# A change to a kernel

A Trainium2 kernel in raw Bass. Each change is traced through the code before it is run; then its result is given, and at the end why.

## The inputs

The reference program's inputs, by name, type and shape:

~~~text
x: float32 [1, 2048, 256]
ctx_768: float32 [1, 1601, 192]
g_xattn: float32 [1]
g_ffn: float32 [1]
L0_xattn_Wq: float32 [256, 256]
L0_xattn_bq: float32 [256]
L0_xattn_Wk: float32 [256, 192]
L0_xattn_bk: float32 [256]
L0_xattn_Wv: float32 [256, 192]
L0_xattn_bv: float32 [256]
L0_xattn_Wo: float32 [256, 256]
L0_xattn_bo: float32 [256]
L0_ffn_clip_x: float32 [1]
L0_ffn_clip_down: float32 [1]
L0_ffn_w_gate: float32 [704, 256]
L0_ffn_w_up: float32 [704, 256]
L0_ffn_w_down: float32 [256, 704]
~~~

## The kernel

This version passes the check below. Parts that the changes do not touch are left out, as marked.

~~~python
from contextlib import ExitStack
import numpy as np
import concourse.bass as bass
from concourse import mybir
F32 = mybir.dt.float32
BF16 = mybir.dt.bfloat16
ALU = mybir.AluOpType
ACT = mybir.ActivationFunctionType
AX = mybir.AxisListType
I32 = mybir.dt.int32
RMAX = bass.bass_isa.ReduceOp.max
P = 128
NQ, D = 2048, 256
NK, DC = 1601, 192
HEADS, HD = 16, 16
SCALE = 1.0 / float(np.sqrt(HD))
FF = 704
EPS = 1e-5
QMAX = 127.0
MAGIC = 1.5 * 2.0 ** 23
TOK = NQ // P
QB = 512
NB = NQ // QB
GH = 4
NG = HEADS // GH
KT = -(-NK // P)
KLAST = NK - (KT - 1) * P
TERMS = 6
SHIFT = TERMS * HD
QROWS = SHIFT + 3
K_PART = [2, 1, 0, 1, 0, 0]
Q_RUNS = [3, 2, 1]
PSLOTS = 4
ROOT_GUESS = 1597463007.0
WARM, WARM_LOAD, WARM_X, WARM_H = 14, 54, 44, 48
LAG = 2
PRING = 4
HALVES = D // P
CC = DC // 2
KCH = [(0, 401), (401, 400), (801, 400), (1201, 400)]
IT = -(-FF // P)
ILAST = FF - (IT - 1) * P
QT = QB // P
TILES = GH * QT
MAIN = NK // 512
TAIL0 = MAIN * 512
CHUNKS = [([i], r) for i in range(TILES) for r in range(MAIN)]
CHUNKS += [(list(range(a, b)), MAIN) for a, b in ((0, 6), (6, 11), (11, TILES))]
NCH = len(CHUNKS)
EARLY = 24
SOON = 7
MXR, SCR = 4, 3
def chunk_plan():
    plan = []
    for s in range(KT):
        who, s, n, total, first = (1, s, SOON, NCH - EARLY, EARLY) if s < SOON else (2, s - SOON, KT - SOON, EARLY, 0)
        plan.append([(who, first + c) for c in range(total * s // n, total * (s + 1) // n)])
    return plan
PLAN = chunk_plan()
def extra_plan():
    plan = {}
    for t in range(12):
        plan.setdefault((2, SOON + t) if t < KT - SOON else (3, t - KT + SOON), []).append(("o", t))
    for k in range(8 + 6):
        plan.setdefault((3, 4 + 8 * k // 14), []).append(("w", k))
    plan[3, 11].append(("d", 0))
    plan[3, KT - 1] = [("p", q) for q in range(4)]
    return plan
EXTRA = extra_plan()
EXTRAS = [e for at in sorted(EXTRA) for e in EXTRA[at]]
LASTP = EXTRAS.index(("p", 0))
def score_bank(g, i):
    return (i + g) % SCR
def score_back(g, i):
    return {0: 1, 1: 4, 2: 4}.get(i, SCR) if g == 0 else SCR
def rows(kt):
    return P if kt < KT - 1 else KLAST
def irows(i):
    return P if i < IT - 1 else ILAST
def build(nc, x, ctxT, WqT, WkT, WvT, WoP, bq, bk, bv, bo, wg, wu, wd, g_x, g_f, clip_x, clip_d, out):
    with ExitStack() as ctx:
        sb = lambda name, shape, dt=F32: ctx.enter_context(nc.sbuf_tensor(name, shape, dt))
        sem = lambda name: ctx.enter_context(nc.semaphore(name))
        x_sb = sb("x_sb", [P, TOK, D])
        KSf = sb("KSf", [P, HEADS * NK // 2])
        KS = KSf[:, :].bitcast(BF16).rearrange("p (h n) -> p h n", h=HEADS)
        QS = sb("QS", [P, NG, GH, QB], BF16)
        V = sb("V", [P, KT, HEADS, 2 * HD])
        probs = sb("probs", [P, PRING, GH, QB])
        big = sb("big", [P, 4 * NQ])
        OT = big[:, 0:2 * NQ].rearrange("p (a n) -> p a n", a=2)
        OdT = big[:, 2 * NQ:2 * NQ + 2 * QB].rearrange("p (a n) -> p a n", a=2)
        xn = sb("xn", [P, TOK, D])
        ident = sb("ident", [P, P])
        identb = sb("identb", [P, P], BF16)
# ... lines 96 to 98 left out
        bk_sb = sb("bk_sb", [P, HALVES])
        mx = sb("mx", [P, 2, TILES, MAIN + 1])
        hmx = sb("hmx", [P, 32])
        nm = sb("nm", [P, 32])
        nmT = sb("nmT", [P, 32])
        nmr = sb("nmr", [P, 32])
        nparts = sb("nparts", [P, 3, 32], BF16)
        U = sb("U", [P, 2, QB])
        UT = sb("UT", [P, QB])
        rs = sb("rs", [P, QB // 32])
        R = sb("R", [P, QB])
        stats = sb("stats", [P, TOK, 6])
        mv = sb("mv", [P, TOK, 2])
        std = sb("std", [P, TOK])
        root = sb("root", [P, 3, TOK])
        far = sb("far", [P, 3, TOK])
        rstd = sb("rstd", [P, TOK])
        eps_sb = sb("eps_sb", [P, 1])
        magic = sb("magic", [P, 1])
        unmagic = sb("unmagic", [P, 1])
        scal = sb("scal", [P, 24])
        w_f = xn[:, 0:IT, :]
        wint = xn[:].rearrange("p t d -> p (t d)")[:, IT * D:IT * D + 3 * IT * D // 2].bitcast(BF16).rearrange(
            "p (w i d) -> p w i d", w=3, i=IT)
        wsc = sb("wsc", [P, 3, IT])
        winv = sb("winv", [P, 3, IT])
        PS = ctx.enter_context(nc.psum_tensor("PS", [P, 8, 512], F32))
        pw = probs[:].rearrange("p a b n -> p (a b n)")
        pf = pw[:, 0:2048].rearrange("p (s n) -> p s n", s=PSLOTS)
        pres = pw[:, 2048:4096].rearrange("p (s n) -> p s n", s=PSLOTS)
        parts = pw[:, 4096:7168].bitcast(BF16).rearrange("p (s k n) -> p s k n", s=PSLOTS, k=3)
        wq_sb = pw[:, 7168:7680].rearrange("p (a m) -> p a m", a=HALVES)
        wka, wkb = pw[0:CC, 7680:7936], pw[0:CC, 7936:8192]
        ctxa, ctxb = big[0:CC, 4096:4096 + NK], big[0:CC + 1, 5700:5700 + NK]
        wva, wvb = big[0:CC, 7302:7558], big[0:CC + 1, 7558:7814]
        ctxx = V[:].rearrange("p a b c -> p (a b c)")
        xn2 = lambda n: (big[:, 4 * NQ - 12 * D + 4 * D * n:4 * NQ - 8 * D + 4 * D * n].rearrange("p (t d) -> p t d", t=4) if n < 3
                         else xn[:, 12:16, :])
        xnT = OT
        hid = KSf[:, 0:IT * NQ].rearrange("p (i n) -> p i n", i=IT)
# ... lines 139 to 142 left out
        wdT = qs[:, 2 * HALVES * FF:2 * HALVES * FF + IT * D].rearrange("p (i d) -> p i d", i=IT)
        qsf = qs[:, 2 * HALVES * FF + IT * D:3 * GH * QB].bitcast(F32)
        hq = big[:, 0:IT * NQ // 2].bitcast(BF16).rearrange("p (i n) -> p i n", i=IT)
        upb = ctxx[:, 4 * QB:8 * QB].rearrange("p (r n) -> p r n", r=4)
        silu = ctxx[:, 0:4 * QB].rearrange("p (r n) -> p r n", r=4)
        diag = qsf[:, 0:D].rearrange("p (a n) -> p a n", a=2)
        ones = qsf[:, D:D + P]
        wrow = qsf[:, D + P:2 * D + P]
        (TGX, TGF, CX, CD, AMAX, AALL, SX, INVX, HMAX, HALL, SH, INVH, SIGX, SIGD, EX, ED, DUMMY) = range(17)
        col = lambda c: scal[:, c:c + 1]
        q_scr = nc.dram_tensor("q_scr", [HEADS, 3, HD, NQ], BF16, kind="Internal").ap()
        k_scr = nc.dram_tensor("k_scr", [3, HEADS, HD, NK], BF16, kind="Internal").ap()
        m_scr = nc.dram_tensor("m_scr", [3, GH * QB], BF16, kind="Internal").ap()
        x_in = [sem(f"x_in{i}") for i in range(4)]
        ctx_in, wk_in, wq_in, bq_in, wv_in = (sem("ctx_in"), sem("wk_in"), sem("wq_in"), sem("bq_in"), sem("wv_in"))
        wo_in, small_in = (sem("wo_in"), sem("small_in"))
        consts = sem("consts")
        stat_ch, st2, far_ch, u_ch, nm_ch = (sem("stat_ch"), sem("st2"), sem("far_ch"), sem("u_ch"), sem("nm_ch"))
        var_ready, std_ready, rstd_ready, xn_ready = (sem("var_ready"), sem("std_ready"), sem("rstd_ready"), sem("xn_ready"))
        mm_done, evac = (sem("mm_done"), sem("evac"))
        parts_out = [sem(f"parts_out{i}") for i in range(PSLOTS)]
        res_done, mid_cast, parts_done = (sem("res_done"), sem("mid_cast"), sem("parts_done"))
        k_in = [sem(f"k_in{i}") for i in range(NG)]
        q_in = [sem(f"q_in{i}") for i in range(NG)]
        ones_in = sem("ones_in")
        mx_scores, mx_reduced, nparts_ready, m_out, shift_in = (sem("mx_scores"), sem("mx_reduced"), sem("nparts_ready"), sem("m_out"), sem("shift_in"))
        scores, exp_done, probs_free = (sem("scores"), sem("exp_done"), sem("probs_free"))
        u_ready, r_ready, u_free, odd_moved, odd_free = (sem("u_ready"), sem("r_ready"), sem("u_free"), sem("odd_moved"), sem("odd_free"))
        tanh_ready, sig_ready, bias_ch, bias_done = (sem("tanh_ready"), sem("sig_ready"), sem("bias_ch"), sem("bias_done"))
        wload, wmax, wq_ch, wint_ready, diag_ready = (sem("wload"), sem("wmax"), sem("wq_ch"), sem("wint_ready"), sem("diag_ready"))
        extra_mm, extra_done = (sem("extra_mm"), sem("extra_done"))
        o_mm, x2_ready, var2, std2, xn2_ready = (sem("o_mm"), sem("x2_ready"), sem("var2"), sem("std2"), sem("xn2_ready"))
        scales_ready = sem("scales_ready")
        amax_ready, amax_all, sc_ready, f_u, f_xq = (sem("amax_ready"), sem("amax_all"), sem("sc_ready"), sem("f_u"), sem("f_xq"))
        tr_mm, turned_act, turned_dve = (sem("tr_mm"), sem("turned_act"), sem("turned_dve"))
        gu_mm, silu_ready, up_ready, h_pool, h_ready = (sem("gu_mm"), sem("silu_ready"), sem("up_ready"), sem("h_pool"), sem("h_ready"))
        table_in = sem("table_in")
        hmax_ready, hmax_all, sch_ready, hu_ready, hp_ready = (sem("hmax_ready"), sem("hmax_all"), sem("sch_ready"), sem("hu_ready"), sem("hp_ready"))
        hl_ready, hq_ready = (sem("hl_ready"), sem("hq_ready"))
        d_mm, y_tmp, y_ready, y_last, stored = (sem("d_mm"), sem("y_tmp"), sem("y_ready"), sem("y_last"), sem("stored"))
        START = [("k", 0, 0), ("t", 0, 0), ("t", 1, 0), ("k", 0, 1), ("q", 0, 0), ("k", 0, 2), ("k", 0, 3)]
        FIRST = len(START)
        LATER = [("q", 1, 0)] + [("k", 1, c) for c in range(4)]
        for n in range(1, NB):
            LATER += [("t", 0, n), ("t", 1, n), ("q", 0, n), ("q", 1, n)]
        VALUES = [("v", kt, 0) for kt in range(KT)]
        START += LATER + VALUES
        SB = 4
        HOST = 5
        at = {e: i for i, e in enumerate(START)}
        PARTED = [e for e in START if e[0] in "kq"]
# ... lines 194 to 196 left out
        LENT, LOWERED = 3, 2
        OWN = 2
        POOLED = [k for k in range(NB * IT - 2) if k % 3 != 2]
        pooled = lambda k: sum(i <= k for i in POOLED)
        direct = lambda k: k + 1 - pooled(k)
        def tile_read(eng, k):
            if k in POOLED:
                eng.wait_ge(up_ready, pooled(k))
            else:
                eng.wait_ge(h_ready, direct(k))
        def tile_formed(eng, k):
            if k in POOLED:
                eng.wait_ge(h_pool, pooled(k))
            else:
                eng.wait_ge(h_ready, direct(k))
# ... lines 212 to 214 left out
        def _(sp):
            for n in range(4):
                if n == 1:
                    sp.dma_start(ctxa[:, :], ctxT[0:CC, :]).then_inc(ctx_in, 16)
                    sp.dma_start(ctxb[0:CC, :], ctxT[CC:DC, :]).then_inc(ctx_in, 16)
                    sp.dma_start(wq_sb[:, :, :], WqT.rearrange("(a p) m -> p a m", p=P)).then_inc(wq_in, 16)
                sp.dma_start(x_sb[:, 4 * n:4 * n + 4, :], x[512 * n:512 * n + 512, :].rearrange("(t p) d -> p t d", p=P)).then_inc(x_in[n], 16)
            sp.dma_start(wva[:, :], WvT[0:CC, :]).then_inc(wv_in, 16)
            sp.dma_start(wvb[0:CC, :], WvT[CC:DC, :]).then_inc(wv_in, 16)
# ... lines 224 to 228 left out
            sp.wait_ge(consts, 5)
            sp.dma_start(KS[SHIFT:QROWS, 1:HEADS, :], KS[SHIFT:QROWS, 0:1, :].to_broadcast([3, HEADS - 1, NK])).then_inc(ones_in, 16)
            def parts_to_dram(i, ps=range(3)):
                kind, m, c = PARTED[i]
                w = width(PARTED[i])
                if kind == "k":
                    if 2 in ps:
                        sp.wait_ge(parts_done, i + 1)
                        dst = k_scr.rearrange("s h d n -> (h d) s n")[P * m:P * m + P, :, KCH[c][0]:KCH[c][0] + w]
                        sp.dma_start(dst, parts[:, i % PSLOTS, :, 0:w]).then_inc(parts_out[i % PSLOTS], 16)
                    return
                for p in ps:
                    sp.wait_ge((evac, mid_cast, parts_done)[p], (at[PARTED[i]] if p == 0 else i) + 1)
                    sp.dma_start(q_scr[8 * m:8 * m + 8, p, :, QB * c:QB * c + w], parts[:, i % PSLOTS, p, 0:w]).then_inc(parts_out[i % PSLOTS], 16)
            def all_in_dram(n, first=0):
                for r in range(PSLOTS):
                    last = max([i for i in range(first, n) if i % PSLOTS == r], default=None)
                    if last is not None:
                        sp.wait_ge(parts_out[r], stored_by(r, last + 1))
            def load_k(g):
                for t in range(TERMS):
                    sp.dma_start(KS[HD * t:HD * t + HD, GH * g:GH * g + GH, :],
                                 k_scr[K_PART[t], GH * g:GH * g + GH].rearrange("h d n -> d h n")).then_inc(k_in[g], 16)
            def load_q(b, g):
                r0 = 0
                for n in Q_RUNS:
                    sp.dma_start(QS[r0:r0 + HD * n, g, :, :],
                                 q_scr[GH * g:GH * g + GH, 0:n, :, bass.ds(b * QB, QB)].rearrange("h s d n -> (s d) h n")).then_inc(q_in[g], 16)
                    r0 += HD * n
            def shift(b, g):
                n = group(b, g)
                sp.wait_ge(nparts_ready, n + 1)
                for a in range(4):
                    sp.dma_start(m_scr.rearrange("s (c a r) -> a c s r", c=16, a=4)[a], nparts[32 * a:32 * a + 16, :, :]).then_inc(m_out, 16)
                sp.wait_ge(m_out, 64 * n + 64)
                sp.dma_start(QS[SHIFT:SHIFT + 3, g, :, :], m_scr.rearrange("s (h n) -> s h n", h=GH)).then_inc(shift_in, 16)
                sp.wait_ge(shift_in, 16 * n + 16)
            q0 = part_at[("q", 0, 0)]
            for i in range(HOST):
                parts_to_dram(i)
            all_in_dram(q0 + 1, q0)
            load_q(0, 0)
            all_in_dram(HOST)
            load_k(0)
            load_q(0, 1)
            load_k(1)
            for i in range(HOST, len(PARTED)):
                parts_to_dram(i)
            shift(0, 0)
            all_in_dram(len(PARTED))
            for g in (2, 3):
                load_q(0, g)
                load_k(g)
            def body(b, last):
                for g in range(NG):
                    if not (last and g == NG - 1):
                        shift(b + (g + 1) // NG, (g + 1) % NG)
                    if not last:
                        sp.wait_ge(scores, 52 * group(b, g) + 52)
                        load_q(b + 1, g)
                    if g % 2 and not (last and g == NG - 1):
                        sp.wait_ge(u_free, group(b, g) + 3)
                        for j in range(GH):
                            sp.dma_start(OT[32 * j + HD:32 * j + 2 * HD, g // 2, bass.ds(b * QB, QB)],
                                         OdT[32 * j:32 * j + HD, g // 2, :]).then_inc(odd_moved, 16)
                        sp.wait_ge(odd_moved, 64 * (2 * b + g // 2) + 64)
                        sp.sem_inc(odd_free, 1)
# ... lines 296 to 298 left out
            for t in range(TOK):
                if t < TOK - 4:
                    sp.wait_ge(y_ready, t + 1)
                else:
                    sp.wait_ge(y_last, t - TOK + 5)
                sp.dma_start(out[P * t:P * t + P, :], xn[:, t, :]).then_inc(stored, 16)
            sp.wait_ge(stored, 16 * TOK)
        @block.gpsimd
        def _(pool):
            def const(n, ins):
                ins.then_inc(consts, 1)
                pool.wait_ge(consts, n)
# ... lines 311 to 321 left out
            def low_part(i):
                w = width(PARTED[i])
                s = i % PSLOTS
                pool.wait_ge(mid_cast, i + 1)
                pool.tensor_tensor(parts[:, s, 2, 0:w], pres[:, s, 0:w], parts[:, s, 1, 0:w], ALU.subtract).then_inc(parts_done, 1)
# ... lines 327 to 334 left out
            def w_views(w):
                if w < 2:
                    return w_f, wint[:, w, :, :], IT
                flat = lambda v: v.rearrange("p a b -> p (a b)")[:, 0:2 * FF].rearrange("p (a b) -> p a b", a=2)
                return flat(w_f), flat(wint[:, w]), 2
            def load_weight(w):
                if w < 2:
                    src = (wg, wu)[w]
                    pool.dma_start(w_f[:, 0:IT - 1, :], src[0:(IT - 1) * P, :].rearrange("(i p) d -> p i d", p=P)).then_inc(wload, 16)
                    pool.dma_start(w_f[0:ILAST, IT - 1, :], src[(IT - 1) * P:FF, :]).then_inc(wload, 16)
                else:
                    pool.dma_start(w_views(w)[0], wd.rearrange("(i p) d -> p i d", p=P)).then_inc(wload, 16)
            def round_weight(w):
                wv, wi, nt = w_views(w)
                done = w * (IT + 1)
                pool.wait_ge(wmax, w + 1)
                for i in range(nt):
                    pool.tensor_scalar(wv[:, i, :], wv[:, i, :], winv[:, w, i:i + 1], MAGIC, ALU.mult, ALU.add).then_inc(wq_ch, 1)
                pool.wait_ge(wq_ch, done + nt)
                pool.tensor_scalar(wv, wv, MAGIC + QMAX, MAGIC - QMAX - 1, ALU.min, ALU.max).then_inc(wq_ch, 1)
                pool.wait_ge(wq_ch, done + nt + 1)
                pool.tensor_scalar(wi, wv, -MAGIC, 1.0, ALU.add, ALU.mult).then_inc(wint_ready, 1)
                pool.wait_ge(wint_ready, w + 1)
            pool.wait_ge(evac, at[("t", 1, NB - 1)] + 1)
            pool.wait_ge(parts_done, len(PARTED))
            const(11, pool.memset(w_f[ILAST:P, IT - 1, :], 1.0))
            load_weight(0)
            pool.wait_ge(tanh_ready, 2)
            pool.wait_ge(xn_ready, TOK)
            pool.tensor_scalar(bo_sb[:, :], bo_sb[:, :], col(TGX), 0.0, ALU.mult, ALU.add).then_inc(bias_ch, 1)
            pool.wait_ge(bias_ch, 1)
            for t in range(TOK):
                pool.tensor_tensor(x_sb[:, t, :], x_sb[:, t, :], bo_sb[:, :], ALU.add).then_inc(bias_done, 1)
            pool.wait_ge(parts_done, len(PARTED))
            round_weight(0)
            load_weight(1)
            def outputs(b, last):
                for g in range(NG):
                    n = group(b, g)
                    if last and g == NG - 1:
                        break
                    pool.wait_ge(r_ready, n + 1)
                    if g % 2:
                        pool.wait_ge(odd_free, 2 * b + g // 2 + 1)
                        dst = OdT[:, g // 2, :]
                    else:
                        dst = OT[:, g // 2, bass.ds(b * QB, QB)]
                    pool.tensor_tensor(dst, U[:, g % 2, :], R[:, :], ALU.mult).then_inc(u_free, 1)
                    if last and g == 1:
                        round_weight(1)
                        load_weight(2)
                    if last and g == 2:
                        round_weight(2)
            with pool.Fori(0, NB - 1) as b:
# ... lines 389 to 392 left out
            for k in POOLED:
                n, i = k // IT, k % IT
                r = irows(i)
                pool.wait_ge(up_ready, pooled(k))
                pool.tensor_tensor(hid[0:r, i, QB * n:QB * n + QB], silu[0:r, k % 4, :], upb[0:r, k % 4, :], ALU.mult).then_inc(h_pool, 1)
                if r < P:
                    pool.wait_ge(h_pool, pooled(k))
# ... lines 400 to 402 left out
            for n in range(1, NB):
                h = hid[:, LENT:IT - 1, QB * n:QB * n + QB]
                pool.tensor_scalar(h, h, col(INVH), MAGIC, ALU.mult, ALU.add).then_inc(hp_ready, 1)
            for t in range(TOK - 4):
                pool.wait_ge(y_tmp, t + 1)
                pool.tensor_tensor(xn[:, t, :], xn[:, t, :], x_sb[:, t, :], ALU.add).then_inc(y_ready, 1)
        @block.scalar
        def _(act):
# ... lines 411 to 414 left out
            def sqrt_var(n):
                act.wait_ge(var_ready, 4 * n + 4)
                act.activation(std[:, 4 * n:4 * n + 4], mv[:, 4 * n:4 * n + 4, 1], ACT.Sqrt, bias=eps_sb[:, 0:1]).then_inc(std_ready, 1)
            def middle(k):
                w = width(PARTED[k])
                s = k % PSLOTS
                act.wait_ge(res_done, k + 1)
                act.activation(parts[:, s, 1, 0:w], pres[:, s, 0:w], ACT.Identity).then_inc(mid_cast, 1)
            act.wait_ge(consts, 3)
            for i, e in enumerate(START):
                kind, m, c = e
                src = PS[:, i % SB, :]
                if i == 0:
                    sqrt_var(0)
                if i == FIRST:
                    for n in range(1, 4):
                        sqrt_var(n)
                    act.wait_ge(small_in, 80)
                    act.activation(col(TGX), col(TGX), ACT.Tanh).then_inc(tanh_ready, 1)
                    act.activation(col(TGF), col(TGF), ACT.Tanh).then_inc(tanh_ready, 1)
                    act.activation(scal[:, EX:EX + 2], scal[:, CX:CX + 2], ACT.Exp, scale=-1.0).then_inc(sig_ready, 1)
                act.wait_ge(mm_done, i + 1)
                if kind == "t":
                    act.activation(xnT[:, m, QB * c:QB * c + QB], src, ACT.Identity).then_inc(evac, 1)
                elif kind == "v":
                    r = rows(m)
                    act.activation(V[0:r, m, :, 0:HD], src[0:r, 0:D].rearrange("p (h d) -> p h d", h=HEADS), ACT.Identity).then_inc(evac, 1)
                else:
                    w = width(e)
                    bias = (bk_sb if kind == "k" else bq_sb)[:, m:m + 1]
                    k = part_at[e]
                    s = k % PSLOTS
                    if i == 0:
                        act.wait_ge(bq_in, 32)
                    if k >= PSLOTS:
                        act.wait_ge(parts_out[s], stored_by(s, k))
                    act.activation(parts[:, s, 0, 0:w], src[:, 0:w], ACT.Identity, bias=bias)
                    act.activation(pf[:, s, 0:w], src[:, 0:w], ACT.Identity, bias=bias).then_inc(evac, 1)
                    if k > HOST:
                        middle(k - 1)
                    if k == len(PARTED) - 1:
                        middle(k)
            def output_out(b, g):
                n = group(b, g)
                act.wait_ge(probs_free, KT * n + KT + PRING)
                act.wait_ge(u_free, n + 1)
                act.activation(U[:, g % 2, :], PS[:, SCR, :], ACT.Identity).then_inc(u_ready, 1)
            def exps(b, g, kt, between=None):
                n = group(b, g)
                r = rows(kt)
                q = KT * n + kt
                act.wait_ge(probs_free, q + 1)
                for j in range(GH):
                    if j == 2 and between:
                        output_out(*between)
                    act.wait_ge(scores, 4 * q + j + 1)
                    act.activation(probs[0:r, (KT * g + kt) % PRING, j, :], PS[0:r, score_bank(g, GH * kt + j), :], ACT.Exp, scale=SCALE).then_inc(exp_done, 1)
            for r in range(PSLOTS):
                act.wait_ge(parts_out[r], stored_by(r, len(PARTED)))
            for kt in range(LAG):
                exps(0, 0, kt)
            def body(b, last):
                for g in range(NG):
                    for kt in range(LAG, KT):
                        exps(b, g, kt)
                    if not (last and g == NG - 1):
                        for kt in range(LAG):
                            exps(b + (g + 1) // NG, (g + 1) % NG, kt, (b, g) if kt == LAG - 1 else None)
                    else:
                        output_out(b, g)
# ... lines 485 to 487 left out
            act.wait_ge(var2, TOK)
            act.activation(std[:, TOK - 4:TOK], mv[:, TOK - 4:TOK, 1], ACT.Sqrt, bias=eps_sb[:, 0:1]).then_inc(std2, 1)
            act.activation(col(DUMMY), eps_sb[:, 0:1], ACT.Silu).then_inc(table_in, 1)
            act.wait_ge(sc_ready, 1)
            act.wait_ge(xn2_ready, 1)
            def turned_x(n):
                act.wait_ge(tr_mm, n + 1)
                act.activation(xqT[:, :, QB * n:QB * n + QB], PS[:, 4 + n, :].bitcast(BF16).rearrange("p (a q) -> p a q", a=HALVES),
                               ACT.Identity).then_inc(turned_act, 1)
            for n in (1, 3):
                if n == 3:
                    act.wait_ge(xn2_ready, 2)
                act.activation(xn2(n), xn2(n), ACT.Identity, scale=col(INVX), bias=magic[:, 0:1]).then_inc(f_u, 1)
            for n in range(2):
                turned_x(n)
            act.wait_ge(scales_ready, 1)
            for k in range(NB * IT):
# ... lines 505 to 507 left out
                if k >= 4:
                    tile_formed(act, k - 4)
                act.activation(silu[0:r, k % 4, :], PS[0:r, 2 * (k % 4), :], ACT.Silu, scale=winv[0:r, 0, i:i + 1]).then_inc(silu_ready, 1)
                if k in POOLED:
                    act.activation(upb[0:r, k % 4, :], PS[0:r, 2 * (k % 4) + 1, :], ACT.Identity, scale=winv[0:r, 1, i:i + 1]).then_inc(up_ready, 1)
            act.wait_ge(sch_ready, 1)
            def round_h(n, r, i0, i1):
                h = hid[0:r, i0:i1, QB * n:QB * n + QB]
                act.activation(h, h, ACT.Identity, scale=scal[0:r, INVH:INVH + 1], bias=magic[0:r, 0:1]).then_inc(hu_ready, 1)
            def lower_clip_h(n, r, i0, i1):
                act.activation(hq[0:r, i0:i1, QB * n:QB * n + QB], hid[0:r, i0:i1, QB * n:QB * n + QB], ACT.Relu,
                               bias=unmagic[0:r, 0:1]).then_inc(hl_ready, 1)
            for n in range(NB):
                i0, i1 = (OWN, IT - 1) if n == 0 else (0, LENT)
# ... lines 522 to 528 left out
        def _(pe):
            def start_tile(i):
                kind, m, c = e = START[i]
                dst = PS[:, i % SB, :]
                if i >= SB:
                    pe.wait_ge(evac, i - SB + 1)
                if kind == "k":
                    if i == 0:
                        pe.wait_ge(ctx_in, 32)
                        pe.wait_ge(wk_in, 32)
                    c0, w = KCH[c]
                    pe.matmul(dst[:, 0:w], wka[:, P * m:P * m + P], ctxa[:, c0:c0 + w], start=True, stop=False)
                    mm = pe.matmul(dst[:, 0:w], wkb[:, P * m:P * m + P], ctxb[0:CC, c0:c0 + w], start=False, stop=True)
                elif kind == "t":
                    if m == 0:
                        pe.wait_ge(xn_ready, 4 * c + 4)
                    if m == 0 and c == 0:
                        pe.wait_ge(consts, 2)
                    for t in range(4):
                        mm = pe.transpose(dst[:, P * t:P * t + P], xn[:, 4 * c + t, P * m:P * m + P], ident[:, :])
                elif kind == "q":
                    if m == 0 and c == 0:
                        pe.wait_ge(wq_in, 16)
                    pe.wait_ge(evac, at[("t", 1, c)] + 1)
                    for a in range(HALVES):
                        mm = pe.matmul(dst[:, :], wq_sb[:, a, P * m:P * m + P], xnT[:, a, QB * c:QB * c + QB], start=(a == 0), stop=(a == 1))
                else:
                    if m == 0:
                        pe.wait_ge(wv_in, 48)
                        pe.wait_ge(consts, 4)
                    r = rows(m)
                    pe.matmul(dst[0:r, 0:D], ctxa[:, P * m:P * m + r], wva[:, :], start=True, stop=False)
                    mm = pe.matmul(dst[0:r, 0:D], ctxb[:, P * m:P * m + r], wvb[:, :], start=False, stop=True)
                mm.then_inc(mm_done, 1)
            def keep_warm(n, bank):
                for _ in range(n):
                    pe.matmul(PS[:, bank, 0:P], ident[:, :], ident[:, :], start=True, stop=True)
            pe.wait_ge(consts, 2)
            keep_warm(WARM, 7)
            for i in range(FIRST):
                start_tile(i)
            keep_warm(WARM_LOAD, 7)
            def max_chunk(b, g, c):
                n = group(b, g)
                tiles, r = CHUNKS[c]
                if c == 0:
                    pe.wait_ge(k_in[g], 96)
                    pe.wait_ge(q_in[g], 48 * b + 48)
                pe.wait_ge(mx_reduced, NCH * n + c + 1)
                bank = 4 + (NCH * g + c) % MXR
                w = 512 if r < MAIN else NK - TAIL0
                for k, i in enumerate(tiles):
                    j, t = i // QT, i % QT
                    mm = pe.matmul(PS[:, bank, k * w:k * w + w], QS[0:SHIFT, g, j, P * t:P * t + P], KS[0:SHIFT, GH * g + j, 512 * r:512 * r + w],
                                   start=True, stop=True)
                mm.then_inc(mx_scores, 1)
            def qk(b, g, kt, j):
                n = group(b, g)
                if kt == 0 and j == 0:
                    pe.wait_ge(shift_in, 16 * n + 16)
                r = rows(kt)
                i = GH * kt + j
                if not (isinstance(n, int) and n == 0 and i < SCR):
                    pe.wait_ge(exp_done, 4 * KT * n + i + 1 - score_back(g, i))
                pe.matmul(PS[0:r, score_bank(g, i), :], KS[0:QROWS, GH * g + j, P * kt:P * kt + r], QS[0:QROWS, g, j, :],
                          start=True, stop=True).then_inc(scores, 1)
            def pv(b, g, kt):
                n = group(b, g)
                r = rows(kt)
                if kt == 0:
                    pe.wait_ge(u_ready, n + 1)
                pe.wait_ge(exp_done, 4 * (KT * n + kt) + 4)
                for j in range(GH):
                    mm = pe.matmul(PS[32 * j:32 * j + 32, SCR, :], V[0:r, kt, GH * g + j, :], probs[0:r, (KT * g + kt) % PRING, j, :],
                                   start=(kt == 0), stop=(kt == KT - 1), skip_group_check=True)
                mm.then_inc(probs_free, 1)
            def step(b, g, kt, pvs, chunks):
                chunks = list(chunks)
                for j in range(GH):
                    if kt is not None:
                        qk(b, g, kt, j)
                    if chunks:
                        max_chunk(*chunks.pop(0))
                    if j == 1 and pvs is not None:
                        pv(*pvs)
                while chunks:
                    max_chunk(*chunks.pop(0))
# ... lines 616 to 621 left out
            pe.wait_ge(evac, len(START))
            pe.wait_ge(ones_in, 16)
            for kt in range(LAG):
                step(0, 0, kt, None, [])
# ... lines 626 to 691 left out
            def turn_x(n):
                pe.wait_ge(f_xq, n + 1)
                dst = PS[:, 4 + n, :].bitcast(BF16)
                for a in range(HALVES):
                    for t in range(4):
                        mm = pe.transpose(dst[:, QB * a + P * t:QB * a + P * t + P], xq[:, 4 * n + t, P * a:P * a + P], identb[:, :])
                mm.then_inc(tr_mm, 1)
# ... lines 699 to 729 left out
        @block.vector
        def _(dve):
            chained = [0]
            def link(ins):
                chained[0] += 1
                ins.then_inc(stat_ch, 1)
                dve.wait_ge(stat_ch, chained[0])
            def stats_of(n):
                dve.wait_ge(x_in[n], 16)
                for t in range(4 * n, 4 * n + 4):
                    chained[0] += 1
                    dve.bn_stats(stats[:, t, :], x_sb[:, t, :]).then_inc(stat_ch, 1)
                dve.wait_ge(stat_ch, chained[0])
                for t in range(4 * n, 4 * n + 4):
                    dve.bn_aggr(mv[:, t, :], stats[:, t, :]).then_inc(var_ready, 1)
            def inverse_root(n):
                dve.wait_ge(std_ready, n + 1)
                dve.reciprocal(rstd[:, 4 * n:4 * n + 4], std[:, 4 * n:4 * n + 4]).then_inc(rstd_ready, 1)
            def normalise(n):
                inverse_root(n)
                dve.wait_ge(rstd_ready, n + 1)
                for t in range(4 * n, 4 * n + 4):
                    dve.tensor_scalar(xn[:, t, :], x_sb[:, t, :], mv[:, t, 0:1], rstd[:, t:t + 1], ALU.subtract, ALU.mult).then_inc(xn_ready, 1)
            def cut(i, step):
                if not 0 <= i < HOST:
                    return
                w = width(PARTED[i])
                s = i % PSLOTS
                if step == 0:
                    dve.wait_ge(evac, at[PARTED[i]] + 1)
                    if i >= PSLOTS:
                        dve.wait_ge(parts_done, i - PSLOTS + 1)
                    dve.tensor_tensor(pres[:, s, 0:w], pf[:, s, 0:w], parts[:, s, 0, 0:w], ALU.subtract).then_inc(res_done, 1)
                elif step == 1:
                    dve.wait_ge(res_done, i + 1)
                    dve.tensor_copy(parts[:, s, 1, 0:w], pres[:, s, 0:w]).then_inc(mid_cast, 1)
                else:
                    dve.wait_ge(mid_cast, i + 1)
                    dve.tensor_tensor(parts[:, s, 2, 0:w], pres[:, s, 0:w], parts[:, s, 1, 0:w], ALU.subtract).then_inc(parts_done, 1)
            stats_of(0)
            normalise(0)
            for i in range(HOST + 1):
                cut(i, 0)
                cut(i - 1, 2)
                cut(i, 1)
            for n in range(1, 4):
                stats_of(n)
            for n in range(1, 4):
                normalise(n)
            dve.sem_inc(probs_free, PRING)
            dve.sem_inc(u_free, 2)
            dve.sem_inc(u_ready, 1)
            dve.sem_inc(odd_free, 2)
            dve.sem_inc(mx_reduced, MXR)
            dve.wait_ge(consts, 7)
            def weight_scales(w):
                nt = IT if w < 2 else 2
                wv = w_f[:, :, :] if w < 2 else w_f.rearrange("p a b -> p (a b)")[:, 0:2 * FF].rearrange("p (a b) -> p a b", a=2)
                dve.wait_ge(wload, (32, 64, 80)[w])
                link(dve.tensor_reduce(wsc[:, w, 0:nt], wv, AX.X, ALU.max, apply_absolute_value=True))
                link(dve.tensor_scalar(wsc[:, w, 0:nt], wsc[:, w, 0:nt], 1.0 / QMAX, None, ALU.mult))
                dve.reciprocal(winv[:, w, 0:nt], wsc[:, w, 0:nt]).then_inc(wmax, 1)
            def reduce_chunk(b, g, c):
                n = group(b, g)
                tiles, r = CHUNKS[c]
                bank = PS[:, 4 + (NCH * g + c) % MXR, :]
                dve.wait_ge(mx_scores, NCH * n + c + 1)
                i, w = tiles[0], NK - TAIL0
                src = bank if r < MAIN else bank[:, 0:len(tiles) * w].rearrange("p (i k) -> p i k", k=w)
                dve.tensor_reduce(mx[:, g % 2, i:i + len(tiles), r], src, AX.X, ALU.max).then_inc(mx_reduced, 1)
                if c == NCH - 1:
                    dve.wait_ge(mx_reduced, NCH * n + NCH + MXR)
                    dve.tensor_reduce(nm[:, 0:TILES], mx[:, g % 2, :, :], AX.X, ALU.max, negate=True).then_inc(nm_ch, 1)
                    dve.wait_ge(nm_ch, 5 * n + 1)
                    dve.transpose(nmT[:, :], nm[:, :]).then_inc(nm_ch, 1)
# ... lines 805 to 819 left out
            def output_scales():
                dve.wait_ge(scores, 4 * KT * (NB * NG - 1))
                link(dve.tensor_scalar(wsc[:, 2, 0:2], wsc[:, 2, 0:2], col(TGF), None, ALU.mult))
                link(dve.memset(ones, 1.0))
                for a in range(2):
                    last = dve.tensor_scalar(diag[:, a, :], ident[:, :], wsc[:, 2, a:a + 1], None, ALU.mult)
                last.then_inc(diag_ready, 1)
            def inverse_roots():
                n = TOK - 4
                y, v, t = (root[:, k, 0:n] for k in range(3))
                link(dve.tensor_scalar(v, mv[:, 0:n, 1], EPS, None, ALU.add))
                link(dve.tensor_scalar(t.bitcast(I32), v.bitcast(I32), 1, None, ALU.logical_shift_right))
                link(dve.tensor_scalar(y.bitcast(I32), t.bitcast(I32), -1.0, ROOT_GUESS, ALU.mult, ALU.add))
                for step in range(3):
                    link(dve.tensor_tensor(t, y, y, ALU.mult))
                    link(dve.scalar_tensor_tensor(t, t, -0.5, v, ALU.mult, ALU.mult))
                    out = rstd[:, 0:n] if step == 2 else y
                    link(dve.scalar_tensor_tensor(out, t, 1.5, y, ALU.add, ALU.mult))
            def second_normalise(n, signal):
                for t in range(4):
                    q = 4 * n + t
                    last = dve.tensor_scalar(xn2(n)[:, t, :], x_sb[:, q, :], mv[:, q, 0:1], rstd[:, q:q + 1], ALU.subtract, ALU.mult)
                if signal:
                    last.then_inc(xn2_ready, 1)
            def x_after(t, src):
                dve.scalar_tensor_tensor(x_sb[:, t, :], src, col(TGX), x_sb[:, t, :], ALU.mult, ALU.add).then_inc(x2_ready, 1)
            def x_stats(t):
                dve.wait_ge(x2_ready, t + 1)
                dve.bn_stats(stats[:, t, :], x_sb[:, t, :]).then_inc(st2, 1)
            def x_ends(t0, t1):
                dve.tensor_reduce(far[:, 0, t0:t1], x_sb[:, t0:t1, :], AX.X, ALU.max).then_inc(far_ch, 1)
                dve.tensor_reduce(far[:, 1, t0:t1], x_sb[:, t0:t1, :], AX.X, ALU.min).then_inc(far_ch, 1)
            def extra(e):
                kind, k = EXTRAS[e]
# ... lines 854 to 859 left out
                if kind == "o":
# ... lines 861 to 864 left out
                    dve.wait_ge(st2, k + 1)
                    dve.bn_aggr(mv[:, k, :], stats[:, k, :]).then_inc(var2, 1)
                    if k == TOK - 5:
                        dve.wait_ge(var2, TOK - 4)
                elif kind == "d":
                    dve.tensor_copy(wrow, bank[:, 0:D]).then_inc(extra_done, 1)
                elif k < 8:
                    w, a, part = k // 4, (k // 2) % 2, k % 2
                    n0, n1 = ((0, 512), (512, FF))[part]
                    if k == 0:
                        dve.wait_ge(scores, 4 * KT * (NB * NG - 1))
                    dve.tensor_copy(wT[:, w, a, n0:n1], src[:, 0:n1 - n0]).then_inc(extra_done, 1)
                else:
                    r = irows(k - 8)
# ... lines 879 to 881 left out
            def body(b, last):
                done = 0
                for g in range(NG):
# ... lines 885 to 906 left out
                    dve.wait_ge(u_ch, 2 * n + 1)
                    dve.reciprocal(rs[:, :], UT[:, HD:QB:32]).then_inc(u_ch, 1)
                    dve.wait_ge(u_ch, 2 * n + 2)
                    dve.wait_ge(u_free, n + 2)
# ... lines 911 to 915 left out
            dve.wait_ge(odd_free, 2 * NB)
            dve.tensor_tensor(OdT[:, 1, :], U[:, 1, :], R[:, :], ALU.mult).then_inc(u_free, 1)
            dve.wait_ge(sig_ready, 1)
            link(dve.tensor_scalar(scal[:, EX:EX + 2], scal[:, EX:EX + 2], 1.0, None, ALU.add))
# ... lines 920 to 926 left out
            for t in range(TOK - 4, TOK):
                dve.wait_ge(st2, t + 1)
                dve.bn_aggr(mv[:, t, :], stats[:, t, :]).then_inc(var2, 1)
            x_ends(TOK - 4, TOK)
            dve.wait_ge(var2, TOK)
# ... lines 932 to 944 left out
            def round_x(n):
                chained[0] += 1
                dve.tensor_scalar(xn2(n), xn2(n), col(INVX), MAGIC, ALU.mult, ALU.add).then_inc(stat_ch, 1)
            def clip_x(n):
                if n % 2:
                    dve.wait_ge(f_u, n // 2 + 1)
                else:
                    dve.wait_ge(stat_ch, chained[0])
                link(dve.tensor_scalar(xq[:, 4 * n:4 * n + 4, :], xn2(n), -MAGIC, QMAX, ALU.add, ALU.min))
                dve.tensor_scalar(xq[:, 4 * n:4 * n + 4, :], xq[:, 4 * n:4 * n + 4, :], -QMAX - 1, None, ALU.max).then_inc(f_xq, 1)
            round_x(0)
            clip_x(0)
            dve.tensor_scalar(winv[:, 0:2, :], wsc[:, 0:2, :], col(SX), None, ALU.mult).then_inc(scales_ready, 1)
            clip_x(1)
            round_x(2)
# ... lines 960 to 967 left out
            BACK = 2
            for k in range(NB * IT + BACK):
                if k < NB * IT and k not in POOLED:
# ... lines 971 to 973 left out
                    dve.scalar_tensor_tensor(hid[0:r, i, QB * n:QB * n + QB], PS[0:r, 2 * (k % 4) + 1, :], winv[0:r, 1, i:i + 1],
                                             silu[0:r, k % 4, :], ALU.mult, ALU.mult).then_inc(h_ready, 1)
                if k >= BACK:
                    q = k - BACK
# ... lines 978 to 987 left out
            def round_h(n, i0, i1):
                chained[0] += 1
                h = hid[:, i0:i1, QB * n:QB * n + QB]
                dve.tensor_scalar(h, h, col(INVH), MAGIC, ALU.mult, ALU.add).then_inc(stat_ch, 1)
                dve.wait_ge(stat_ch, chained[0])
            def clip_h(n):
                q = lambda r, i0, i1: hq[0:r, i0:i1, QB * n:QB * n + QB]
                def both(r, i0, i1):
                    link(dve.tensor_scalar(q(r, i0, i1), hid[0:r, i0:i1, QB * n:QB * n + QB], -MAGIC, QMAX, ALU.add, ALU.min))
                    dve.tensor_scalar(q(r, i0, i1), q(r, i0, i1), -QMAX - 1, None, ALU.max).then_inc(hq_ready, 1)
                if n == 0:
                    dve.wait_ge(hu_ready, 1)
# ... lines 1000 to 1009 left out
            def scaled(n):
                for t in range(4 * n, 4 * n + 4):
                    dve.wait_ge(d_mm, t + 1)
                    dve.tensor_tensor(xn[:, t, :], PS[:, t % 6, 0:D], wrow, ALU.mult).then_inc(y_tmp, 1)
                    if n == NB - 1:
                        dve.wait_ge(y_tmp, t + 1)
                        dve.tensor_tensor(xn[:, t, :], xn[:, t, :], x_sb[:, t, :], ALU.add).then_inc(y_last, 1)
            round_h(0, 0, OWN)
            clip_h(0)
# ... lines 1019 to 1024 left out
def _wo_rows(wo):
    import numpy as _np
    pairs = wo.reshape(2, 2, 4, 16, 256).transpose(2, 1, 3, 0, 4)
    laid = _np.zeros((4, 2, 16, 4, 256), wo.dtype)
    laid[:, :, :, 0:2] = pairs
    laid[:, 0, :, 2] = pairs[:, 0, :, 1]
    laid[:, 0, :, 3] = pairs[:, 1, :, 1]
    return laid.reshape(128, 4, 256)
def kernel(**inputs):
# ... lines 1034 to 1050 left out
    aps = [nc.dram_tensor("in_" + k, v.shape, _mybir.dt.from_np(v.dtype), kind="ExternalInput").ap() for k, v in laid.items()]
    out = nc.dram_tensor("out", (2048, 256), _mybir.dt.float32, kind="ExternalOutput").ap()
# ... lines 1053 to 1056 left out
~~~

## The check

Each version is built for the chip and then run in the instruction-level simulator with its race detector on. The run must end, and the outputs must be finite and agree with the reference within bounds. A version can fail by a data race, a semaphore race, a deadlock, NaN or inf, wrong values, a read of memory that it has not written, or a refusal by the build. The simulator fills memory that was never written with NaN and refuses most reads of bytes that still belong to an earlier tile.

## Change 1, to the kernel above

~~~diff
--- before.py
+++ after.py
@@ -32,7 +32,7 @@
 Q_RUNS = [3, 2, 1]
 PSLOTS = 4
 ROOT_GUESS = 1597463007.0
-WARM, WARM_LOAD, WARM_X, WARM_H = 14, 54, 44, 48
+WARM, WARM_LOAD, WARM_X, WARM_H = 14, 40, 44, 48
 LAG = 2
 PRING = 4
 HALVES = D // P
@@ -44,9 +44,10 @@
 TILES = GH * QT
 MAIN = NK // 512
 TAIL0 = MAIN * 512
-CHUNKS = [([i], r) for i in range(TILES) for r in range(MAIN)]
+CHUNKS = [([i], r) for r in range(MAIN) for i in range(TILES)]
 CHUNKS += [(list(range(a, b)), MAIN) for a, b in ((0, 6), (6, 11), (11, TILES))]
 NCH = len(CHUNKS)
+KSPLIT = 1024
 EARLY = 24
 SOON = 7
 MXR, SCR = 4, 3
@@ -113,6 +114,7 @@
         root = sb("root", [P, 3, TOK])
         far = sb("far", [P, 3, TOK])
         rstd = sb("rstd", [P, TOK])
+        shift1 = sb("shift1", [P, TOK])
         eps_sb = sb("eps_sb", [P, 1])
         magic = sb("magic", [P, 1])
         unmagic = sb("unmagic", [P, 1])
@@ -158,6 +160,7 @@
         wo_in, small_in = (sem("wo_in"), sem("small_in"))
         consts = sem("consts")
         stat_ch, st2, far_ch, u_ch, nm_ch = (sem("stat_ch"), sem("st2"), sem("far_ch"), sem("u_ch"), sem("nm_ch"))
+        shift_ready, xn_act = (sem("shift_ready"), sem("xn_act"))
         var_ready, std_ready, rstd_ready, xn_ready = (sem("var_ready"), sem("std_ready"), sem("rstd_ready"), sem("xn_ready"))
         mm_done, evac = (sem("mm_done"), sem("evac"))
         parts_out = [sem(f"parts_out{i}") for i in range(PSLOTS)]
@@ -245,10 +248,10 @@
                     last = max([i for i in range(first, n) if i % PSLOTS == r], default=None)
                     if last is not None:
                         sp.wait_ge(parts_out[r], stored_by(r, last + 1))
-            def load_k(g):
+            def load_k(g, n0=0, n1=NK):
                 for t in range(TERMS):
-                    sp.dma_start(KS[HD * t:HD * t + HD, GH * g:GH * g + GH, :],
-                                 k_scr[K_PART[t], GH * g:GH * g + GH].rearrange("h d n -> d h n")).then_inc(k_in[g], 16)
+                    sp.dma_start(KS[HD * t:HD * t + HD, GH * g:GH * g + GH, n0:n1],
+                                 k_scr[K_PART[t], GH * g:GH * g + GH, :, n0:n1].rearrange("h d n -> d h n")).then_inc(k_in[g], 16)
             def load_q(b, g):
                 r0 = 0
                 for n in Q_RUNS:
@@ -268,8 +271,10 @@
                 parts_to_dram(i)
             all_in_dram(q0 + 1, q0)
             load_q(0, 0)
+            all_in_dram(HOST - 1)
+            load_k(0, 0, KSPLIT)
             all_in_dram(HOST)
-            load_k(0)
+            load_k(0, KSPLIT, NK)
             load_q(0, 1)
             load_k(1)
             for i in range(HOST, len(PARTED)):
@@ -360,7 +365,8 @@
             const(11, pool.memset(w_f[ILAST:P, IT - 1, :], 1.0))
             load_weight(0)
             pool.wait_ge(tanh_ready, 2)
-            pool.wait_ge(xn_ready, TOK)
+            pool.wait_ge(xn_ready, 8)
+            pool.wait_ge(xn_act, 8)
             pool.tensor_scalar(bo_sb[:, :], bo_sb[:, :], col(TGX), 0.0, ALU.mult, ALU.add).then_inc(bias_ch, 1)
             pool.wait_ge(bias_ch, 1)
             for t in range(TOK):
@@ -429,6 +435,10 @@
                 if i == FIRST:
                     for n in range(1, 4):
                         sqrt_var(n)
+                    for n in (2, 3):
+                        act.wait_ge(shift_ready, n - 1)
+                        for t in range(4 * n, 4 * n + 4):
+                            act.activation(xn[:, t, :], x_sb[:, t, :], ACT.Identity, scale=rstd[:, t:t + 1], bias=shift1[:, t:t + 1]).then_inc(xn_act, 1)
                     act.wait_ge(small_in, 80)
                     act.activation(col(TGX), col(TGX), ACT.Tanh).then_inc(tanh_ready, 1)
                     act.activation(col(TGF), col(TGF), ACT.Tanh).then_inc(tanh_ready, 1)
@@ -541,7 +551,10 @@
                     mm = pe.matmul(dst[:, 0:w], wkb[:, P * m:P * m + P], ctxb[0:CC, c0:c0 + w], start=False, stop=True)
                 elif kind == "t":
                     if m == 0:
-                        pe.wait_ge(xn_ready, 4 * c + 4)
+                        if c < 2:
+                            pe.wait_ge(xn_ready, 4 * c + 4)
+                        else:
+                            pe.wait_ge(xn_act, 4 * c - 4)
                     if m == 0 and c == 0:
                         pe.wait_ge(consts, 2)
                     for t in range(4):
@@ -574,6 +587,8 @@
                 if c == 0:
                     pe.wait_ge(k_in[g], 96)
                     pe.wait_ge(q_in[g], 48 * b + 48)
+                if g == 0 and c == TILES * KSPLIT // 512:
+                    pe.wait_ge(k_in[0], 192)
                 pe.wait_ge(mx_reduced, NCH * n + c + 1)
                 bank = 4 + (NCH * g + c) % MXR
                 w = 512 if r < MAIN else NK - TAIL0
@@ -742,12 +757,13 @@
                 dve.wait_ge(stat_ch, chained[0])
                 for t in range(4 * n, 4 * n + 4):
                     dve.bn_aggr(mv[:, t, :], stats[:, t, :]).then_inc(var_ready, 1)
+            RORD = {0: 1, 2: 2, 3: 3, 1: 4}
             def inverse_root(n):
                 dve.wait_ge(std_ready, n + 1)
                 dve.reciprocal(rstd[:, 4 * n:4 * n + 4], std[:, 4 * n:4 * n + 4]).then_inc(rstd_ready, 1)
             def normalise(n):
                 inverse_root(n)
-                dve.wait_ge(rstd_ready, n + 1)
+                dve.wait_ge(rstd_ready, RORD[n])
                 for t in range(4 * n, 4 * n + 4):
                     dve.tensor_scalar(xn[:, t, :], x_sb[:, t, :], mv[:, t, 0:1], rstd[:, t:t + 1], ALU.subtract, ALU.mult).then_inc(xn_ready, 1)
             def cut(i, step):
@@ -772,10 +788,16 @@
                 cut(i, 0)
                 cut(i - 1, 2)
                 cut(i, 1)
-            for n in range(1, 4):
-                stats_of(n)
-            for n in range(1, 4):
-                normalise(n)
+                if i == 0:
+                    stats_of(1)
+            stats_of(2)
+            stats_of(3)
+            for n in (2, 3):
+                inverse_root(n)
+                dve.wait_ge(rstd_ready, RORD[n])
+                dve.scalar_tensor_tensor(shift1[:, 4 * n:4 * n + 4], mv[:, 4 * n:4 * n + 4, 0], -1.0, rstd[:, 4 * n:4 * n + 4],
+                                         ALU.mult, ALU.mult).then_inc(shift_ready, 1)
+            normalise(1)
             dve.sem_inc(probs_free, PRING)
             dve.sem_inc(u_free, 2)
             dve.sem_inc(u_ready, 1)
~~~

### Trace

1. The hunks in order.
- `WARM_LOAD` goes from 54 to 40: fewer warm-up matmuls into bank 7.
- `CHUNKS` is reordered so that r is the outer index and the tile the inner; `KSPLIT = 1024` is new.
- `shift1` is added, [P, 16] F32. Semaphores `shift_ready` and `xn_act` are added.
- `load_k` takes a column range. Group 0 is loaded in two halves, both on `k_in[0]`, with an extra `all_in_dram(HOST - 1)`.
- Pool waits for `xn_ready` 8 and `xn_act` 8 in place of `xn_ready` 16.
- ACT normalises blocks 2 and 3 of `xn`.
- PE transposes wait on `xn_ready` or `xn_act` according to c.
- `max_chunk` waits for `k_in[0]` 192 at c = 32.
- DVE gets `RORD`, the new order of statistics, and the `shift1` computation.

2. Warm-up. `keep_warm(WARM_LOAD, 7)` writes bank 7 with `ident`, as before, only fewer times. No semaphore counts these matmuls, so nothing else moves.

3. Chunk order. MAIN = 1601 // 512 = 3 and TILES = 16, so there are 48 single chunks plus 3 tail chunks and NCH = 51. Chunk 0 is ([0], 0), chunk 16 is ([0], 1), chunk 32 is ([0], 2), chunk 47 is ([15], 2), and 48 to 50 are the tails. `reduce_chunk` writes `mx[:, g % 2, i:i + len(tiles), r]` from the same list, so each (i, r) is written once. The final reduction waits for `mx_reduced` NCH * n + NCH + MXR, which counts all 51 plus the seed of 4. Bank (51g + c) % 4 and the wait `NCH * n + c + 1` depend only on c. The reorder closes.

4. Does chunk 32 fall where the second half begins? `TILES * KSPLIT // 512` = 32, whose r = 2 reads columns 1024 to 1535. Chunks 0 to 31 read columns 0 to 1023. The tails read 1536 to 1600, after the 192 wait in PE program order. The mapping is right provided the counts mean what they are used for.

5. Is the DRAM source of the first half complete? PARTED begins k(0,0), k(0,1), q(0,0), k(0,2), k(0,3). `all_in_dram(4)` covers parts 0 to 3, which hold columns 0 to 1200, and 1024 is within that. Slot 0 also serves part 4. ACT writes that slot only after `act.wait_ge(parts_out[s], stored_by(s, k))`, so part 4's store cannot start before part 0's store has counted. `all_in_dram(HOST)` then covers part 4 before columns 1024 to 1600 are read. The body of `stored_by` is left out; its call pattern is the passing one.

6. What does `k_in[0]` count? `load_k(0, 0, KSPLIT)` issues six DMAs, each with `then_inc(k_in[g], 16)`, 96 in all. Then `all_in_dram(HOST)` waits only on `parts_out`. Next `load_k(0, KSPLIT, NK)` issues six more DMAs on the same `k_in[0]`, up to 192. SP never waits on `k_in[0]` between the two batches.

7. Who waits at 96? PE runs `pe.wait_ge(k_in[g], 96)` at c = 0, then reads `KS[0:SHIFT, ..., 0:512]`. With twelve DMAs possibly in flight, can 96 be made from a mixture? The `parts_out[0]` wait may already be met, or may be met soon after the first batch is issued, since it depends on part 4's store and not on the loads. A second-half DMA may therefore post increments while a first-half DMA is still landing. The Trainium skill's page on DMA says completion is not FIFO per issuing engine, and that two DMAs in flight sharing one semaphore let a wait be filled by the later DMA's early increments. For instance, five first-half DMAs give 80, and 16 from the sixth and the second batch together give 96, while some of the sixth term's rows 80 to 95 still hold nothing.

8. Does another wait order the first half before PE's read? At c = 0 PE also waits for `q_in[0]` 48, which belongs to `load_q(0, 0)`, issued earlier. `pe.wait_ge(evac, len(START))` and `ones_in` concern ACT and the ones rows. None depends on completion of the first `load_k`. The 96 wait is the only guard and is ambiguous. The 192 wait is sound, being the total. Before the change group 0 counted exactly 96, so its wait was the total. This is a finding: a wait that different increments can meet, with an unordered KS read behind it.

9. DVE order. `inverse_root` now runs for 0, 2, 3, 1, so `rstd_ready` counts 1 to 4 in that order, matching `RORD`. `std_ready` comes from ACT in order 0, 1, 2, 3, so `wait_ge(std_ready, n + 1)` for 2 is 3, for 3 is 4 and for 1 is 2. Statistics stay in order 0, 1, 2, 3, so `var_ready` 4n + 4 is still right.

10. Is `shift1` written before it is read? DVE waits for `rstd_ready`, then computes -mean * rstd and increments `shift_ready`. ACT waits for 1 at n = 2 and 2 at n = 3. `rstd` is complete before `shift1`, so both pointer operands are ordered. The result x * rstd - mean * rstd equals the old formula up to rounding. Both operands are F32 in SBUF, one value per partition.

11. Could this deadlock? At i = FIRST ACT does `sqrt_var(1..3)` before waiting for `shift_ready`. DVE needs only those values to produce it. `stats_of(1)` inside the cut loop waits, apart from DVE's own `stat_ch`, only for `x_in[1]`, which SP issues without waiting on DVE. No cycle appears.

12. PE's c = 2 waits for `xn_act` 4 and c = 3 for 8; c = 0 and 1 wait for `xn_ready` 4 and 8. DVE makes 8 `xn_ready` increments and ACT makes 8 `xn_act`. Pool's two waits of 8 cover every reader of `x_sb` in the normalisation before its bias add overwrites `x_sb`. These close.

13. Weighing. The normalisation move, chunk order and DRAM dependency all hold. The shared `k_in[0]` does not: its wait at 96 comes while a second set of six DMAs may be incrementing, with no order between the sets. It is met at the very first max chunk. The increments themselves make the wait ambiguous, so a semaphore race is the likeliest report, ahead of a data race on KS. Passing would require the checker to treat same-queue DMA increments as ordered, which the Trainium skill does not support.

Verdict before the run: it fails with a semaphore race (chance of passing: 9 in 100).

### Result

The version failed with a semaphore race.

~~~text
SemaphoreRace: PE (I-2702) waits for semaphore $132 k_in0 >= 96, which can be met by SP (I-92) (incremented it to 16), SP (I-93) (incremented it to 32), SP (I-94) (incremented it to 48), SP (I-95) (incremented it to 64), SP (I-96) (incremented it to 80), SP (I-97) (incremented it to 96) and also by SP (I-97) (incremented it to 96), SP (I-102) (incremented it to 112), SP (I-103) (incremented it to 128), SP (I-104) (incremented it to 144), SP (I-105) (incremented it to 160), SP (I-106) (incremented it to 176): on hardware the wait may pass after either.
~~~

## Trying a fix

Step 7 found it: PE I-2702 wants `k_in0` at 96 from SP I-92 to I-97, yet I-97 with I-102 to I-106, up to 176, also qualifies. The second half needs its own semaphore; an SP wait between batches would serialise the loads.

~~~diff
--- before.py
+++ after.py
@@ -167,4 +167,5 @@
         res_done, mid_cast, parts_done = (sem("res_done"), sem("mid_cast"), sem("parts_done"))
         k_in = [sem(f"k_in{i}") for i in range(NG)]
+        k_late = sem("k_late")
         q_in = [sem(f"q_in{i}") for i in range(NG)]
         ones_in = sem("ones_in")
@@ -252,5 +253,5 @@
                 for t in range(TERMS):
                     sp.dma_start(KS[HD * t:HD * t + HD, GH * g:GH * g + GH, n0:n1],
-                                 k_scr[K_PART[t], GH * g:GH * g + GH, :, n0:n1].rearrange("h d n -> d h n")).then_inc(k_in[g], 16)
+                                 k_scr[K_PART[t], GH * g:GH * g + GH, :, n0:n1].rearrange("h d n -> d h n")).then_inc(k_late if n0 else k_in[g], 16)
             def load_q(b, g):
                 r0 = 0
@@ -589,5 +590,5 @@
                     pe.wait_ge(q_in[g], 48 * b + 48)
                 if g == 0 and c == TILES * KSPLIT // 512:
-                    pe.wait_ge(k_in[0], 192)
+                    pe.wait_ge(k_late, 96)
                 pe.wait_ge(mx_reduced, NCH * n + c + 1)
                 bank = 4 + (NCH * g + c) % MXR
~~~

Each half now has six increments of 16 on its own semaphore, so both waits at 96 are totals and only the proper loads can meet them. One semaphore more should fit. The second half is still awaited at chunk 32, before any tail or `qk` reads it. What remains is a fault hidden behind the first one, perhaps in left-out lines that use `k_in`, or in the moved normalisation, whose printed waits close. Chance of passing: 87 in 100.

The patched version passed the check.

The run confirms that the split load with its own `k_late` is free of the reported race and that the check finds no second fault behind it; the patched version was not run on a chip. The patch cures the fault, adds no wait and gives up nothing: the two halves may still be in flight together, and the reordered chunks, the normalisation on ACT and `WARM_LOAD` at 40 all stay.

## Why change 1 failed

The deciding rule is the Trainium skill's DMA page: completion is not FIFO per issuing engine, and DMAs in flight that share a semaphore can fill each other's count. Before the change the printed lines gave `k_in[0]` only the six increments of one `load_k(0)`, so 96 was the total. By that page a chip could also read K that has not landed; this was not run on one.

The trace in hindsight. The forecast before the run of change 1 was right, and steps 6 to 8 decided it: the count, the mixture, and the absence of another guard. The mixture in step 7, five first-half loads and part of the sixth and of the second batch, is another instance of the race than the one in the message. Step 5 leaned on the left-out body of `stored_by`, and "still hold nothing" in step 7 on left-out lines. The patched version keeps the reordered chunks, the normalisation on ACT and `RORD`, so the simulator accepts what steps 3, 5 and 9 to 12 closed.

To carry over. When one DMA batch is split into two that may be in flight together, check every wait for a partial count of their shared semaphore. Such a count identifies which data has landed only if each increment that it leaves out is ordered after the wait, or after the increments that it counts.
